# Value heads copied by the Scalar engine straight from PSUM into the padded VH and VL operands, replacing a staging buffer and its DMAs

A Trainium2 kernel in raw Bass, reviewed for correctness before it was run.

## The reference

~~~python
import numpy as np
import jax
import jax.numpy as jnp
def _softmax(x, axis=-1):
    return jax.nn.softmax(x, axis=axis)
def _gelu(x):
    return jax.nn.gelu(x, approximate=True)
def _silu(x):
    return jax.nn.silu(x)
def _sigmoid(x):
    return jax.nn.sigmoid(x)
def _layernorm(x, axis=-1, eps=1e-05):
    m = jnp.mean(x, axis=axis, keepdims=True)
    v = jnp.var(x, axis=axis, keepdims=True)
    return (x - m) / jnp.sqrt(v + eps)
def _scatter_add(tgt, idx, src, axis=0):
    return tgt.at[idx].add(src)
def _segment_sum(src, seg, n):
    return jax.ops.segment_sum(src, seg, n)
kernel_name = 'mk_flamingo_gated_d1_seqx_r8_ae8b08'
def setup_inputs(seed: int=0):
    np.random.seed(seed)
    _w = jnp.asarray
    def _rec_inputs():
        import jax
        import jax.numpy as jnp
        _rk = jax.random.key(seed)
        x = -0.0002928 + 1 * jax.random.normal(jax.random.fold_in(_rk, 1), (128, 64, 128), jnp.float32)
        _lenS = 64 - jax.random.randint(jax.random.fold_in(_rk, 7), (128,), 0, max(1, 64 // 4) + 1, jnp.int32)
        _lenS2 = 64 - jax.random.randint(jax.random.fold_in(_rk, 8), (128,), 0, max(1, 64 // 4) + 1, jnp.int32)
        _ctx_1024P = jax.random.normal(jax.random.fold_in(_rk, 11), (128, 16, 128), jnp.float32)
        _ctx_1024c = jax.random.dirichlet(jax.random.fold_in(_rk, 511), 0.3 * jnp.ones((16,), jnp.float32), (128, 64))
        _ctx_1024t = jnp.einsum('bsk,bkd->bsd', _ctx_1024c, _ctx_1024P)
        _ctx_1024t = _ctx_1024t * jax.lax.rsqrt(jnp.mean(jnp.square(_ctx_1024t)) + 1e-12) * 0.953939
        ctx_1024 = -1.39393e-06 + 0.999914 * (_ctx_1024t + 0.3 * jax.random.normal(jax.random.fold_in(_rk, 611), (128, 64, 128), jnp.float32))
        _validS = jnp.arange(64)[None, :] < _lenS[:, None]
        _validS2 = jnp.arange(64)[None, :] < _lenS2[:, None]
        _causal = jnp.tril(jnp.ones((64, 64), dtype=bool))
        mask_BxS2_ik0 = jnp.where(jnp.broadcast_to(_validS2[:, :], (128, 64)), 0, 1).astype(jnp.int32)
        _g = jax.random.normal(jax.random.fold_in(_rk, 9001), (2, 1), jnp.float32)
        _g = jnp.sign(_g) * jnp.maximum(jnp.abs(_g), 1.0) + (_g == 0) * 1.0
        g_xattn = _g[0]
        g_ffn = _g[1]
        return (x, ctx_1024, mask_BxS2_ik0, g_xattn, g_ffn)
    x, ctx_1024, mask_BxS2_ik0, g_xattn, g_ffn = _rec_inputs()
    def _L0_xattn_setup():
        import jax, jax.numpy as jnp
        import numpy as np
        B, S, D, H = (2, 256, 128, 16)
        DK = D // H
        SQRT_DK = DK ** 0.5
        NEG = -1000000000.0
        key = jax.random.key(seed)
        ks = jax.random.split(key, 7)
        scale = 1.0 / np.sqrt(D)
        return {'x': jax.random.normal(ks[0], (B, S, D), jnp.float32), 'encoder_output': jax.random.normal(ks[1], (B, S, D), jnp.float32), 'mask': jax.random.randint(ks[2], (B, S), 0, 2, jnp.int32), 'WQ': jax.random.normal(ks[3], (D, D), jnp.float32) * scale, 'WK': jax.random.normal(ks[4], (D, D), jnp.float32) * scale, 'WV': jax.random.normal(ks[5], (D, D), jnp.float32) * scale, 'WO': jax.random.normal(ks[6], (D, D), jnp.float32) * scale}
    _L0_xattn_all = _L0_xattn_setup()
    _L0_xattn_in = {k: v for k, v in _L0_xattn_all.items() if k in ('WQ', 'WK', 'WV', 'WO')}
    del _L0_xattn_all
    def _L0_ffn_setup():
        import jax, jax.numpy as jnp
        import numpy as np
        DIM = 128
        INTER = 128
        E = 8
        TOPK = 2
        ROUTE_SCALE = 1.0
        SHARED_INTER = 256
        B, S = (4, 256)
        def _moe_forward(x, gate_w, gate_b, w1, b1, w3, b3, w2, b2, ws1, bs1, ws3, bs3, ws2, bs2):
            Bq, Sq, D = x.shape
            xt = x.reshape(-1, D)
            logits = (xt @ gate_w.T + gate_b).astype(jnp.float32)
            scores = jax.nn.softmax(logits, axis=-1)
            top_w, top_i = jax.lax.top_k(scores, TOPK)
            weights = (top_w * ROUTE_SCALE).astype(x.dtype)
            gate_dense = jnp.sum(jax.nn.one_hot(top_i, E, dtype=x.dtype) * weights[..., None], axis=1)
            def expert(w1e, b1e, w3e, b3e, w2e, b2e):
                h = jax.nn.silu(xt @ w1e.T + b1e) * (xt @ w3e.T + b3e)
                return h @ w2e.T + b2e
            outs = jax.vmap(expert)(w1, b1, w3, b3, w2, b2)
            y = jnp.einsum('etd,te->td', outs, gate_dense)
            z = jax.nn.silu(xt @ ws1.T + bs1) * (xt @ ws3.T + bs3) @ ws2.T + bs2
            return (y + z).reshape(Bq, Sq, D)
        key = jax.random.key(seed)
        ks = jax.random.split(key, 10)
        def w(k, shape, scale=0.02):
            return jax.random.normal(k, shape, jnp.float32) * scale
        return {'x': jax.random.normal(ks[0], (B, S, DIM), jnp.float32), 'gate_w': w(ks[1], (E, DIM)), 'gate_b': jnp.zeros((E,), jnp.float32), 'w1': w(ks[2], (E, INTER, DIM)), 'b1': jnp.zeros((E, INTER), jnp.float32), 'w3': w(ks[3], (E, INTER, DIM)), 'b3': jnp.zeros((E, INTER), jnp.float32), 'w2': w(ks[4], (E, DIM, INTER)), 'b2': jnp.zeros((E, DIM), jnp.float32), 'ws1': w(ks[5], (SHARED_INTER, DIM)), 'bs1': jnp.zeros((SHARED_INTER,), jnp.float32), 'ws3': w(ks[6], (SHARED_INTER, DIM)), 'bs3': jnp.zeros((SHARED_INTER,), jnp.float32), 'ws2': w(ks[7], (DIM, SHARED_INTER)), 'bs2': jnp.zeros((DIM,), jnp.float32)}
    _L0_ffn_all = _L0_ffn_setup()
    _L0_ffn_in = {k: v for k, v in _L0_ffn_all.items() if k in ('gate_w', 'gate_b', 'w1', 'b1', 'w3', 'b3', 'w2', 'b2', 'ws1', 'bs1', 'ws3', 'bs3', 'ws2', 'bs2')}
    del _L0_ffn_all
    return {'x': x, 'ctx_1024': ctx_1024, 'mask_BxS2_ik0': mask_BxS2_ik0, 'g_xattn': g_xattn, 'g_ffn': g_ffn, 'L0_xattn_WQ': _L0_xattn_in['WQ'], 'L0_xattn_WK': _L0_xattn_in['WK'], 'L0_xattn_WV': _L0_xattn_in['WV'], 'L0_xattn_WO': _L0_xattn_in['WO'], 'L0_ffn_gate_w': _L0_ffn_in['gate_w'], 'L0_ffn_gate_b': _L0_ffn_in['gate_b'], 'L0_ffn_w1': _L0_ffn_in['w1'], 'L0_ffn_b1': _L0_ffn_in['b1'], 'L0_ffn_w3': _L0_ffn_in['w3'], 'L0_ffn_b3': _L0_ffn_in['b3'], 'L0_ffn_w2': _L0_ffn_in['w2'], 'L0_ffn_b2': _L0_ffn_in['b2'], 'L0_ffn_ws1': _L0_ffn_in['ws1'], 'L0_ffn_bs1': _L0_ffn_in['bs1'], 'L0_ffn_ws3': _L0_ffn_in['ws3'], 'L0_ffn_bs3': _L0_ffn_in['bs3'], 'L0_ffn_ws2': _L0_ffn_in['ws2'], 'L0_ffn_bs2': _L0_ffn_in['bs2']}
def reference(x, ctx_1024, mask_BxS2_ik0, g_xattn, g_ffn, L0_xattn_WQ, L0_xattn_WK, L0_xattn_WV, L0_xattn_WO, L0_ffn_gate_w, L0_ffn_gate_b, L0_ffn_w1, L0_ffn_b1, L0_ffn_w3, L0_ffn_b3, L0_ffn_w2, L0_ffn_b2, L0_ffn_ws1, L0_ffn_bs1, L0_ffn_ws3, L0_ffn_bs3, L0_ffn_ws2, L0_ffn_bs2):
    import jax
    import jax.numpy as jnp
    def _L0_xattn_ref(x, encoder_output, mask, WQ, WK, WV, WO):
        import jax, jax.numpy as jnp
        import numpy as np
        B, S, D, H = (2, 256, 128, 16)
        DK = D // H
        SQRT_DK = DK ** 0.5
        NEG = -1000000000.0
        b, s, d = x.shape
        q = (x @ WQ).reshape(b, s, H, DK).transpose(0, 2, 1, 3)
        k = (encoder_output @ WK).reshape(b, s, H, DK).transpose(0, 2, 1, 3)
        v = (encoder_output @ WV).reshape(b, s, H, DK).transpose(0, 2, 1, 3)
        scores = jnp.einsum('bhqd,bhkd->bhqk', q, k) / SQRT_DK
        future = jnp.triu(jnp.ones((s, s), jnp.int32), 1)
        m = mask[:, None, :, None] + future[None, None, :, :]
        scores = jnp.where(m != 0, NEG, scores)
        attn = jax.nn.softmax(scores, axis=-1)
        ctx = jnp.einsum('bhqk,bhkd->bqhd', attn, v).reshape(b, s, d)
        return ctx @ WO
    def _L0_ffn_ref(x, gate_w, gate_b, w1, b1, w3, b3, w2, b2, ws1, bs1, ws3, bs3, ws2, bs2):
        import jax, jax.numpy as jnp
        import numpy as np
        DIM = 128
        INTER = 128
        E = 8
        TOPK = 2
        ROUTE_SCALE = 1.0
        SHARED_INTER = 256
        B, S = (4, 256)
        def _moe_forward(x, gate_w, gate_b, w1, b1, w3, b3, w2, b2, ws1, bs1, ws3, bs3, ws2, bs2):
            Bq, Sq, D = x.shape
            xt = x.reshape(-1, D)
            logits = (xt @ gate_w.T + gate_b).astype(jnp.float32)
            scores = jax.nn.softmax(logits, axis=-1)
            top_w, top_i = jax.lax.top_k(scores, TOPK)
            weights = (top_w * ROUTE_SCALE).astype(x.dtype)
            gate_dense = jnp.sum(jax.nn.one_hot(top_i, E, dtype=x.dtype) * weights[..., None], axis=1)
            def expert(w1e, b1e, w3e, b3e, w2e, b2e):
                h = jax.nn.silu(xt @ w1e.T + b1e) * (xt @ w3e.T + b3e)
                return h @ w2e.T + b2e
            outs = jax.vmap(expert)(w1, b1, w3, b3, w2, b2)
            y = jnp.einsum('etd,te->td', outs, gate_dense)
            z = jax.nn.silu(xt @ ws1.T + bs1) * (xt @ ws3.T + bs3) @ ws2.T + bs2
            return (y + z).reshape(Bq, Sq, D)
        return _moe_forward(x, gate_w, gate_b, w1, b1, w3, b3, w2, b2, ws1, bs1, ws3, bs3, ws2, bs2)
    x = x + jnp.tanh(g_xattn[0]) * _L0_xattn_ref(_layernorm(x, axis=-1), ctx_1024, mask_BxS2_ik0, L0_xattn_WQ, L0_xattn_WK, L0_xattn_WV, L0_xattn_WO)
    x = x + jnp.tanh(g_ffn[0]) * _L0_ffn_ref(_layernorm(x, axis=-1), L0_ffn_gate_w, L0_ffn_gate_b, L0_ffn_w1, L0_ffn_b1, L0_ffn_w3, L0_ffn_b3, L0_ffn_w2, L0_ffn_b2, L0_ffn_ws1, L0_ffn_bs1, L0_ffn_ws3, L0_ffn_bs3, L0_ffn_ws2, L0_ffn_bs2)
    return x
_drawn_inputs = setup_inputs
def setup_inputs(seed=0):
    import zlib
    import numpy as np
    out = dict(_drawn_inputs(seed))
    spreads = {'L0_ffn_gate_b': (0.0, 0.609),
     'L0_ffn_b1': (0.0, 0.8),
     'L0_ffn_b3': (0.0, 0.8),
     'L0_ffn_b2': (0.0, 0.417),
     'L0_ffn_bs1': (0.0, 0.8),
     'L0_ffn_bs3': (0.0, 0.8),
     'L0_ffn_bs2': (0.0, 0.431)}
    factors = {'L0_ffn_gate_w': 3.433,
     'L0_ffn_w1': 8.0,
     'L0_ffn_w3': 8.0,
     'L0_ffn_w2': 8.0,
     'L0_ffn_ws1': 7.084,
     'L0_ffn_ws3': 7.091,
     'L0_ffn_ws2': 6.442}
    for name, (base, spread) in spreads.items():
        noise = np.random.default_rng([zlib.crc32(name.encode()), seed]).standard_normal(out[name].shape)
        drawn = base * np.exp(spread * noise) if base else spread * noise
        out[name] = jnp.asarray(drawn.astype(out[name].dtype))
    for name, factor in factors.items():
        out[name] = (out[name] * factor).astype(out[name].dtype)
    return out
~~~

## The kernel before

This version passed the check below.

Parts that the change does not touch are left out, as marked.

~~~python
import concourse.bass as bass
from concourse import mybir
from contextlib import ExitStack
BATCH, SEQ, DIM, HEADS = 128, 64, 128, 16
DK = DIM // HEADS
EXPERTS, INTER, TOPK, SHARED = 8, 128, 2, 256
TOKENS = BATCH * SEQ
TILE = 128
TILES = TOKENS // TILE
UT = 2
UNITS = TILES // UT
UTOK = UT * TILE
UB = UTOK // SEQ
HALF = SEQ // 2
NEG = -1.0e30
EPS = 1e-5
SCORE_SCALE = float(DK) ** -0.5
HG = 4
VC = DK + 1
SETUP = 13
GROUP_UNITS = (4,) * 7 + (2, 1, 1)
GT = UT * max(GROUP_UNITS)
STAGES = 3
ROW = DIM + 2
ETILE = 256
REGION = TOKENS + ETILE
SPARE = EXPERTS * REGION
ETILES = (TOPK * TOKENS // ETILE + EXPERTS - 1 + 1) // 2 * 2
SPARES = ETILES - TOPK * TOKENS // ETILE
PADS = EXPERTS + SPARES
WROW = 3 * INTER + 2 + DIM
EARLY = 6
SLOTS = 8
CG = 4
class Group:
    def __init__(self, k, first, units):
        self.k, self.first, self.units = k, first, units
# ... lines 38 to 47 left out
GROUPS = all_groups()
GROUP_OF = [g for g in GROUPS for _ in range(g.units)]
ENDING = {g.last: g for g in GROUPS}
# ... lines 51 to 56 left out
class Links:
    def __init__(self, engine, sem):
        self.engine, self.sem, self.count = engine, sem, 0
    def done(self, ins):
        ins.then_inc(self.sem, 1)
        self.count += 1
    def wait(self, apart=False):
        if apart:
            wait_apart(self.engine, (self.sem, self.count))
        else:
            self.engine.wait_ge(self.sem, self.count)
def wait_apart(engine, *waits):
    for s, v in waits:
# ... lines 70 to 76 left out
def build_program(nc, x, inputs_t, mask, mask_low, attention_w, shared_w, experts, consts, dest_rows, pad_rows, out):
    f32, bf16, i32, u32 = mybir.dt.float32, mybir.dt.bfloat16, mybir.dt.int32, mybir.dt.uint32
    ALU, ACT, AX = mybir.AluOpType, mybir.ActivationFunctionType, mybir.AxisListType
    routed = nc.dram_tensor("routed_rows", [SPARE + SPARES * ETILE, ROW], f32, kind="Internal").ap()
    results = nc.dram_tensor("expert_results", [TOPK * TOKENS + PADS * ETILE, DIM], f32, kind="Internal").ap()
    ctx = ExitStack()
    with ctx:
        def sb(name, shape, dt=f32):
            return ctx.enter_context(nc.sbuf_tensor(name, shape, dt))
        def sem(name):
            return ctx.enter_context(nc.semaphore(name))
        X = sb("X", [128, TILES, DIM])
        X2T = sb("X2T", [128, TOKENS])
        CST = sb("CST", [128, consts.shape[1]])
        DEST = sb("DEST", [128, TOPK, TILES], i32)
# ... lines 92 to 98 left out
        IB = sb("IB", [128, 128], bf16)
        TRI = sb("TRI", [128, HALF], bf16)
        RANK = sb("RANK", [128, 128], bf16)
        ONES = sb("ONES", [128, 128], bf16)
        BASE = sb("BASE", [128, EXPERTS], bf16)
        TG = sb("TG", [128, 2])
        NM = sb("NM", [128, TILES])
        CARRY = sb("CARRY", [128, EXPERTS], bf16)
        AW = sb("AW", [128, attention_w.shape[1]])
        WQ_IN, WK, WV, WO = (AW[:, i * DIM:(i + 1) * DIM] for i in range(4))
        GW, GB = AW[:, 4 * DIM:4 * DIM + EXPERTS], AW[:, 4 * DIM + EXPERTS:4 * DIM + 2 * EXPERTS]
        GATES = AW[:, 4 * DIM + 2 * EXPERTS:4 * DIM + 2 * EXPERTS + 2]
        WQ = sb("WQ", [128, DIM])
        SW = sb("SW", [128, shared_w.shape[1]])
        WS1, WS3 = SW[:, 0:SHARED], SW[:, SHARED:2 * SHARED]
        WS2 = SW[:, 2 * SHARED:2 * SHARED + SHARED // 128 * DIM].rearrange("p (c d) -> p c d", d=DIM)
        BS = SW[:, 2 * SHARED + SHARED // 128 * DIM:2 * SHARED + SHARED // 128 * DIM + 4].rearrange("p (w c) -> p w c", w=2)
        BS2 = SW[:, 2 * SHARED + SHARED // 128 * DIM + 4:]
        MI = sb("MI", [128, TILES], i32)
        (consts_in, weights_in, mask_in, low_in, dest_in, shared_in, gates_done, setup, wq_raw, wq_done, low_done) = (sem(n) for n in (
            "consts_in", "weights_in", "mask_in", "low_in", "dest_in", "shared_in", "gates_done", "setup", "wq_raw", "wq_done", "low_done"))
        BANKS = ctx.enter_context(nc.psum_tensor("BANKS", [128, 8, 512], f32))
        PS = [BANKS[:, i, :] for i in range(8)]
        with ExitStack() as own:
            def sa(name, shape, dt=f32):
                return own.enter_context(nc.sbuf_tensor(name, shape, dt))
            LATE = sa("LATE", [128, SLOTS * 2 * WROW])
            WB = LATE[:, :].rearrange("p (s t c) -> p s t c", s=SLOTS, t=2)
            PH = LATE[:, 0:2 * HEADS * SEQ].rearrange("p (a g c) -> p a g c", a=2, g=4)
            PL = LATE[:, 2 * HEADS * SEQ:2 * HEADS * (SEQ + HALF)].rearrange("p (a g c) -> p a g c", a=2, g=4)
            LOW = LATE[:, 2 * HEADS * (SEQ + HALF):2 * HEADS * (SEQ + HALF) + UNITS * TILE]
            ST1, ST2 = sa("ST1", [128, UT, 6]), sa("ST2", [128, UT, 6])
            MV, RS, VE = sa("MV", [128, 2 * UT, 2]), sa("RS", [128, 2 * UT]), sa("VE", [128, 2 * UT])
            NB, NG = sa("NB", [128, UT]), sa("NG", [128, UT])
            RQ = sa("RQ", [128, 2, UT])
            HALFNEG, EPSV = (sa(n, [128, 2 * UT]) for n in ("HALFNEG", "EPSV"))
            XCT = sa("XCT", [128, 2, 2, UTOK])
            QK = sa("QK", [128, 2, UTOK])
            KB = sa("KB", [128, HG, UTOK])
            MX = sa("MX", [128, 2, 4, HG])
            PT = sa("PT", [128, 3, 512])
            VS = sa("VS", [128, UB * 12, VC])
            VH = sa("VH", [128, 2, 2, UB * 8, VC])
            VL = sa("VL", [128, 2, HG, UB * 4, VC])
            R = sa("R", [128, UT * HEADS])
            A = sa("A", [128, UT, DIM])
            AT = sa("AT", [128, UTOK])
            LM = sa("LM", [128, GT, 2 * EXPERTS])
            I8 = sa("I8", [128, GT, 8], u32)
            OH = sa("OH", [128, GT, TOPK, EXPERTS], bf16)
            OHS = sa("OHS", [128, GT, EXPERTS], bf16)
            CNT = sa("CNT", [128, EXPERTS])
            NL = sa("NL", [128, GT, EXPERTS + TOPK])
            EX = sa("EX", [128, GT, EXPERTS + TOPK])
            Z, RZ = sa("Z", [128, GT]), sa("RZ", [128, GT])
            OP = sa("OP", [128, GT, TOPK, EXPERTS])
            PF = sa("PF", [128, GT, TOPK])
            IDX = sa("IDX", [128, STAGES, TOPK, GT], i32)
            STAGE = sa("STAGE", [128, STAGES, TOPK, GT, ROW])
            S, T, M0, M1 = PS[0:4], PS[4:6], PS[6], PS[7]
            SCORES = BANKS[:, 0:4, :].rearrange("p g (t h k) -> p g t h k", t=UT, h=HG)
            LOGITS, RANKS = T[1][:, UTOK:UTOK + UT * EXPERTS], T[1][:, UTOK + UT * EXPERTS:UTOK + UT * EXPERTS + GT * EXPERTS]
            x_in = [sem("x_in0"), sem("x_in1")]
            t_in = [sem("t_in0"), sem("t_in1")]
            v_in = [sem("v_in0"), sem("v_in1")]
            scattered = [sem(f"scattered{b}") for b in range(STAGES)]
            stage_in = [sem(f"stage_in{b}") for b in range(STAGES)]
            (stat1, stat2, rs_done, qk_ready, qk_out, kb_in, v_ready, vs_out, s_ready, sub_done, exp_done, t_ready, pt_out,
             pv_ready, norm_done, turned, at_out, x2t_out, t1_ready, op_done, lg_done, resid, xn2_done, nl_done, e_done, w_done, oh_done,
             carry_done, idx_done, stage_dest, dve_own, pool_own) = (sem(n) for n in (
                 "stat1", "stat2", "rs_done", "qk_ready", "qk_out", "kb_in", "v_ready", "vs_out", "s_ready", "sub_done", "exp_done",
                 "t_ready", "pt_out", "pv_ready", "norm_done", "turned", "at_out", "x2t_out", "t1_ready", "op_done", "lg_done", "resid",
                 "xn2_done", "nl_done", "e_done", "w_done", "oh_done", "carry_done", "idx_done", "stage_dest",
                 "dve_own", "pool_own"))
            CI, NTI, NTF = sa("CI", [1, EXPERTS], i32), sa("NTI", [1, EXPERTS], i32), sa("NTF", [1, EXPERTS])
            UPTO, INC, SKIP = sa("UPTO", [1, EXPERTS, EXPERTS]), sa("INC", [1, EXPERTS]), sa("SKIP", [1, EXPERTS])
            PAST = sa("PAST", [1, ETILES, EXPERTS])
            PSKIP = sa("PSKIP", [1, ETILES, EXPERTS])
            EOF = sa("EOF", [1, ETILES])
            ROF, RO2 = sa("ROF", [1, ETILES]), sa("RO2", [1, ETILES])
            META = sa("META", [1, ETILES, 2], i32)
            XB = sa("XB", [128, SLOTS, 2, 2, ROW])
            XTB = XCT[:, :, :, :].rearrange("p a b c -> p a (b c)")
            SG = sa("SG", [128, 2, ETILE])
            HT = sa("HT", [128, 2, 2, ETILE])
            YB = sa("YB", [128, 2, 2, DIM])
            YW = sa("YW", [128, 2, 2, 2, DIM])
            SGS = sa("SGS", [128, 2, UTOK])
            HS = sa("HS", [128, 2, 2, UTOK])
            ZB = sa("ZB", [128, UT, DIM])
            TX, H, SH, ZP, YP = PS[0], PS[1:3], PS[3:5], PS[5], PS[6:8]
            SH_EARLY = (PS[0:2], PS[2:4])
            tiles_in = [sem(f"tiles_in{b}") for b in range(SLOTS)]
            sent = [sem(f"sent{b}") for b in range(SLOTS)]
            (count_ready, counts_known, meta_done, padded, tx_ready, tx_out, h_ready, sg_done, ht_done, y_ready, yb_done, yw_done,
             sh_ready, sgs_done, hs_done, z_ready, zb_done, x_done) = (sem(n) for n in (
                 "count_ready", "counts_known", "meta_done", "padded", "tx_ready", "tx_out", "h_ready", "sg_done", "ht_done", "y_ready",
                 "yb_done", "yw_done", "sh_ready", "sgs_done", "hs_done", "z_ready", "zb_done", "x_done"))
# ... lines 197 to 208 left out
            def tiles_of(u):
                return slice(u * UT, (u + 1) * UT)
            def slots_of(u):
                g = GROUP_OF[u]
# ... lines 213 to 218 left out
            STEPS = ETILES // 2
            OWN = (0, 1, 2, 4, 5, 6)
            OWN_LAST = (1, 2)
            TURNS = STEPS // SLOTS
            assert UNITS - EARLY == TURNS * len(OWN) + len(OWN_LAST) and len(OWN_LAST) <= STEPS % SLOTS
            WITHIN = "the expert's number is capped, and the lists and spare tiles hold every row that follows from the counts"
# ... lines 225 to 242 left out
            def _(sp):
# ... lines 244 to 252 left out
                sp.dma_start(DEST[:, :, :], dest_rows).then_inc(dest_in, 16)
                sp.wait_ge(setup, SETUP)
                def step(n):
                    f, i, u, w, v = n + 1, n, n - 1, n - 2, n - 3
                    if is_unit(f + 2):
                        sp.wait_ge(x_in[f % 2], 16 * (f // 2 + 1))
                        load_x(f + 2)
                    if is_unit(f):
                        sp.wait_ge(qk_out, f + 1)
                        if f >= 1:
                            sp.wait_ge(s_ready, f)
                        for j in range(HG):
                            sp.dma_start(KB[j::HG, j, :], QK[j::HG, 1, :]).then_inc(kb_in, 16)
                    if is_unit(f + 2):
                        sp.wait_ge(v_ready, f + 1)
                        load_t(f + 2)
                    if is_unit(w) and w in ENDING:
                        g = ENDING[w]
                        sp.wait_ge(xn2_done, w + 1)
                        sp.dma_start(STAGE[:, g.buf, 1, 0:g.tiles, 0:DIM], STAGE[:, g.buf, 0, 0:g.tiles, 0:DIM]).then_inc(stage_in[g.buf], 16)
                    if is_unit(f):
                        sp.wait_ge(vs_out, f + 1)
                        if f >= 2:
                            sp.wait_ge(pv_ready, f - 1)
                        for j in range(2):
                            rows = slice(SEQ * j, SEQ * j + SEQ)
                            sp.dma_start(VH[rows, f % 2, j, :, :], VS[rows, 0:UB * 8, :]).then_inc(v_in[f % 2], 16)
                        for j in range(HG):
                            rows = slice(HALF * j, HALF * j + HALF)
                            sp.dma_start(VL[rows, f % 2, j, :, :], VS[rows, UB * 8:, :]).then_inc(v_in[f % 2], 16)
                run(step)
                sp.dma_start(routed[SPARE:, :], pad_rows[EXPERTS * ETILE:, :]).then_inc(padded, 16)
                sp.wait_ge(counts_known, 1)
                for e in range(EXPERTS):
                    rows = sp.value_load(CI[0:1, e:e + 1], min_val=0, max_val=TOKENS)
                    sp.dma_start(routed[bass.ds(rows + e * REGION, ETILE), :], pad_rows[e * ETILE:(e + 1) * ETILE, :]).then_inc(padded, 16)
                sp.wait_ge(pv_ready, UNITS)
                sp.wait_ge(meta_done, 1)
                def expert_step(it, j):
                    if not is_step(it, j):
                        return
                    b, turn = slot(j)
                    if later(it, j, SLOTS):
                        sp.wait_ge(sent[b], 64 * (it + turn))
                    _, places = nc.values_load_multi_w_load_instructions(
                        META[0:1, bass.ds((SLOTS * it + j) * 2, 2), :], engines=[mybir.EngineType.SP], min_val=0,
                        max_val=SPARE + (SPARES - 1) * ETILE, skip_runtime_bounds_check_because=WITHIN)
# ... lines 300 to 310 left out
            def _(pe):
                pe.wait_ge(consts_in, 16)
                pe.wait_ge(weights_in, 16)
                nc.tensor.matmul(M1[:, 0:DIM], CENTRE, WQ_IN, start=True, stop=True).then_inc(wq_raw, 1)
                pe.wait_ge(wq_done, 1)
                pe.wait_ge(setup, SETUP)
                def scores(i):
                    for g in range(4):
                        nc.tensor.matmul(S[g].rearrange("p (c k) -> p c k", k=SEQ)[:, :, HALF:], IB[:, :], spread(TRI[:, :], 1, UT * HG),
                                         start=True, stop=False, skip_group_check=True)
                    for t in reversed(range(UT)):
                        for b in range(UB):
                            for g in range(4):
                                rows, cols = slice(32 * g, 32 * g + 32), slice(32 * b, 32 * b + 32)
                                k0 = 0 if t else HALF
                                last = nc.tensor.matmul(
                                    SCORES[cols, g, t, :, k0:], QK[rows, 0, t * TILE + 32 * b:t * TILE + 32 * b + 32],
                                    KB[rows, :, SEQ * b:SEQ * b + SEQ - k0], start=False, stop=True, tile_position=(32 * g, 32 * b),
                                    skip_group_check=True)
                    last.then_inc(s_ready, 1)
# ... lines 331 to 340 left out
                def values(f):
                    ctx_t = XCT[:, f % 2, 1, :]
                    wv_high = WV.rearrange("p (h j d) -> p j h d", j=2, d=DK)
                    wv_low = WV.rearrange("p (g j d) -> p j g d", j=HG, d=DK)
                    for b in range(UB):
                        for j in range(2):
                            nc.tensor.matmul(M1[SEQ * j:SEQ * j + SEQ, 64 * b:64 * b + 64], ctx_t[:, SEQ * b:SEQ * b + SEQ],
                                             wv_high[:, j], start=True, stop=True, tile_position=(0, SEQ * j), skip_group_check=True)
                    for b in range(UB):
                        for j in range(HG):
                            last = nc.tensor.matmul(M1[HALF * j:HALF * j + HALF, 64 * UB + 32 * b:64 * UB + 32 * b + 32],
                                                    ctx_t[:, SEQ * b:SEQ * b + HALF], wv_low[:, j], start=True, stop=True,
                                                    tile_position=(0, HALF * j), skip_group_check=True)
                    last.then_inc(v_ready, 1)
                def p_v(u):
                    high, low = VH[:, u % 2], VL[:, u % 2]
                    width = HEADS * VC
                    for b in range(UB):
                        q = slice(32 * b, 32 * b + 32)
                        nc.tensor.matmul(M0[q, 0:width], LOW[:, u * TILE + 32 * b:u * TILE + 32 * b + 32],
                                         high[:, :, 8 * b:8 * b + 8, :].rearrange("p j h c -> p h j c"), start=True, stop=False,
                                         tile_position=(0, 32 * b), skip_group_check=True)
                    for g in range(4):
                        for b in range(UB):
                            q = slice(32 * b, 32 * b + 32)
                            nc.tensor.matmul(M0[q, g * HG * VC:(g + 1) * HG * VC], PT[:, 2, 128 * g + 32 * b:128 * g + 32 * b + 32],
                                             low[:, :, 4 * b + g, :], start=False, stop=True, tile_position=(0, 32 * b),
                                             skip_group_check=True)
                    for hp in range(8):
                        for b in range(UB):
                            q = slice(32 * b, 32 * b + 32)
                            o = 128 * (hp % 4) + 32 * b
                            last = nc.tensor.matmul(M0[q, width + 2 * hp * VC:width + 2 * (hp + 1) * VC], PT[:, hp // 4, o:o + 32],
                                                    high[:, :, 8 * b + hp, :], start=False, stop=True, tile_position=(0, 32 * b),
                                                    skip_group_check=True)
                    last.then_inc(pv_ready, 1)
                def ranks(g):
                    c = g.tiles * EXPERTS
# ... lines 379 to 397 left out
                def step(n):
                    f, i, u, w, v = n + 1, n, n - 1, n - 2, n - 3
                    g = placing(n)
                    if is_unit(i):
                        pe.wait_ge(kb_in, 16 * HG * (i + 1))
                        pe.wait_ge(qk_out, i + 1)
                        if i >= 1:
# ... lines 405 to 414 left out
                        pe.wait_ge(lg_done, UNITS)
                    if is_unit(u):
                        turn_high(u, 1)
                    if is_unit(w):
                        pe.wait_ge(norm_done, w + 1)
                        for t in range(UT):
                            last = nc.tensor.transpose(M0[:, t * TILE:(t + 1) * TILE], A[:, t, :], ident)
                    if is_unit(v):
                        pe.wait_ge(xn2_done, v + 1)
                        for t, s in enumerate(slots_of(v)):
                            last = nc.tensor.transpose(M0[:, UTOK + t * TILE:UTOK + (t + 1) * TILE],
                                                       STAGE[:, GROUP_OF[v].buf, 0, s, 0:DIM], ident)
                    if is_unit(w) or is_unit(v):
                        last.then_inc(turned, 1)
                    if is_unit(f):
                        pe.wait_ge(t_in[f % 2], 16 * (f // 2 + 1))
                        if f >= 1:
                            pe.wait_ge(vs_out, f)
                        nc.tensor.matmul(M1[:, 0:UTOK], WQ[:, :], XCT[:, f % 2, 0, :], start=True, stop=True)
                        nc.tensor.matmul(M1[:, UTOK:2 * UTOK], WK, XCT[:, f % 2, 1, :], start=True, stop=True).then_inc(qk_ready, 1)
                    if is_unit(u):
                        pe.wait_ge(exp_done, 2 * u + 2)
                        pe.wait_ge(pt_out, 3 * u + 1)
                        turn_low(u)
                    if is_unit(f):
                        pe.wait_ge(qk_out, f + 1)
                        values(f)
                    if is_unit(u):
                        pe.wait_ge(pt_out, 3 * u + 2)
                    if g:
                        pe.wait_ge(oh_done, g.k + 1)
                        if g.k >= 1:
                            pe.wait_ge(carry_done, g.k)
                        last = ranks(g)
                    if is_unit(w):
                        pe.wait_ge(at_out, w + 1)
                        for t in range(UT):
                            last = nc.tensor.matmul(T[1][:, t * DIM:(t + 1) * DIM], AT[:, t * TILE:(t + 1) * TILE], WO, start=True,
                                                    stop=True)
                    if is_unit(v):
                        pe.wait_ge(x2t_out, v + 1)
                        for t in range(UT):
                            last = nc.tensor.matmul(LOGITS[:, t * EXPERTS:(t + 1) * EXPERTS],
                                                    X2T[:, v * UTOK + t * TILE:v * UTOK + (t + 1) * TILE], GW, start=True, stop=True)
                    if g or is_unit(w) or is_unit(v):
                        last.then_inc(t1_ready, 1)
                    if w == UNITS - 1:
                        inner_ahead(0)
                    if v == UNITS - 1:
                        inner_ahead(1)
                    if is_unit(u):
                        pe.wait_ge(pt_out, 3 * u + 3)
                        pe.wait_ge(v_in[u % 2], 16 * (2 + HG) * (u // 2 + 1))
                        if u == 0:
                            pe.wait_ge(low_done, 1)
                        p_v(u)
                run(step)
                pe.wait_ge(carry_done, len(GROUPS))
                nc.tensor.matmul(M1[:, 0:EXPERTS], ONES[:, :], CARRY[:, :], start=True, stop=True).then_inc(count_ready, 1)
                def outer(par):
                    for t in range(UT):
                        for c in range(2):
                            last = nc.tensor.matmul(ZP[:, t * DIM:(t + 1) * DIM], HS[:, par, c, t * TILE:(t + 1) * TILE],
                                                    WS2[:, c, :], start=(c == 0), stop=(c == 1))
                    last.then_inc(z_ready, 1)
                def early_step(m):
                    if 2 <= m < EARLY:
                        pe.wait_ge(hs_done, 2 * m - 2)
                        inner(SH_EARLY[m % 2], m)
                    if m >= 1:
# ... lines 485 to 530 left out
            def _(act):
# ... lines 532 to 536 left out
                nc.scalar.activation(TG[:, :], GATES, ACT.Tanh).then_inc(gates_done, 1)
                act.wait_ge(setup, SETUP)
                def copy(dst, src):
                    return nc.scalar.activation(dst, src, ACT.Copy)
                def p_out(u, c):
                    act.wait_ge(t_ready, 3 * u + c + 1)
                    if c == 0 and u >= 1:
                        act.wait_ge(pv_ready, u)
                    copy(PT[:, c, :], T[c % 2][:, :]).then_inc(pt_out, 1)
                def soften(i):
                    act.wait_ge(rs_done, stats_taken(i - 1))
# ... lines 548 to 550 left out
                def step(n):
# ... lines 552 to 557 left out
                        p_out(u, 0)
                        p_out(u, 1)
                    if is_unit(w):
                        act.wait_ge(turned, turns(n))
                        copy(AT[:, :], M0[:, 0:UTOK]).then_inc(at_out, 1)
                    if is_unit(v):
                        act.wait_ge(turned, turns(n))
                        copy(X2T[:, v * UTOK:(v + 1) * UTOK], M0[:, UTOK:2 * UTOK]).then_inc(x2t_out, 1)
                    if is_unit(f):
                        act.wait_ge(qk_ready, f + 1)
                        if f >= 1:
                            act.wait_ge(kb_in, 16 * HG * f)
                        copy(QK[:, :, :], M1.rearrange("p (a c) -> p a c", a=2)).then_inc(qk_out, 1)
                    if is_unit(u):
                        p_out(u, 2)
                    if is_unit(f):
                        act.wait_ge(v_ready, f + 1)
                        if f >= 1:
                            act.wait_ge(v_in[(f - 1) % 2], 16 * (2 + HG) * ((f - 1) // 2 + 1))
                        copy(VS[:, :, 0:DK], M1[:, 0:UB * 12 * DK].rearrange("p (h d) -> p h d", d=DK)).then_inc(vs_out, 1)
                    if is_unit(i):
                        soften(i)
                    if is_unit(w):
                        act.wait_ge(rs_done, stats_taken(n))
                        act.wait_ge(resid, w + 1)
                        o = GROUP_OF[w]
                        if w == o.first and o.k >= STAGES:
                            act.wait_ge(scattered[o.buf], rows_sent_before(o))
                        for t, s in enumerate(slots_of(w)):
                            ins = nc.scalar.activation(STAGE[:, o.buf, 0, s, 0:DIM], X[:, w * UT + t, :], ACT.Identity,
                                                       bias=NB[:, t:t + 1], scale=RS[:, UT + t:UT + t + 1])
                        ins.then_inc(xn2_done, 1)
                run(step)
                def gate(banks, m):
                    act.wait_ge(sh_ready, m + 1)
                    for c in range(2):
                        nc.scalar.activation(SGS[:, c, :], banks[0][:, c * UTOK:(c + 1) * UTOK], ACT.Silu,
# ... lines 595 to 611 left out
                            b, turn = slot(j - 3)
                            act.wait_ge(sent[b], 64 * (it + turn + 1))
                        for p in range(2):
                            act.wait_ge(yb_done, 2 * n - 1 + p)
                            for a in range(2):
                                nc.scalar.activation(YW[:, (j - 1) % 2, p, a, :], YB[:, p, a, :], ACT.Copy,
                                                     scale=XB[:, (j - 1) % SLOTS, p, a, DIM:DIM + 1]).then_inc(yw_done, 1)
                run_b(act, expert_step)
            @block.vector
            def _(dve):
                own_v = Links(dve, dve_own)
                nc.vector.memset(EPSV[:, :], EPS).then_inc(setup, 1)
                nc.vector.memset(HALFNEG[:, :], -0.5).then_inc(setup, 1)
                nc.vector.memset(CARRY[:, :], 0.0).then_inc(setup, 1)
                nc.vector.memset(KB[:, :, :], 0.0).then_inc(setup, 1)
                nc.vector.memset(VH[:, :, :, :, :], 0.0).then_inc(setup, 1)
                nc.vector.memset(VL[:, :, :, :, :], 0.0).then_inc(setup, 1)
                nc.vector.memset(VS[:, :, DK:], 1.0).then_inc(setup, 1)
                dve.wait_ge(consts_in, 16)
                for dst, name in ((IB, "ident"), (TRI, "tri"), (RANK, "rank"), (ONES, "ones"), (BASE, "base")):
                    nc.vector.tensor_copy(dst[:, :], at[name]).then_inc(setup, 1)
                dve.wait_ge(mask_in, 16)
                nc.vector.tensor_scalar(NM[:, :], MI[:, :], 0.0, SCORE_SCALE, ALU.is_equal, ALU.mult).then_inc(setup, 1)
                dve.wait_ge(wq_raw, 1)
                nc.vector.tensor_copy(WQ[:, :], M1[:, 0:DIM]).then_inc(wq_done, 1)
                dve.wait_ge(gates_done, 1)
                def statistics(u, st, mv, done):
                    for t in range(UT):
                        last = nc.vector.bn_stats(st[:, t, :], X[:, u * UT + t, :])
                    own_v.done(last)
                    own_v.wait(apart=True)
                    for t in range(UT):
                        last = nc.vector.bn_aggr(mv[:, t, :], st[:, t, :])
                    last.then_inc(done, 1)
                def softmax_shift(i):
                    own_v.done(nc.vector.tensor_reduce(out=MX[:, 1], in_=SCORES[:, :, 1], axis=AX.X, op=ALU.max))
                    own_v.wait()
                    nc.vector.tensor_tensor(PH[:, i % 2].rearrange("p g (h k) -> p g h k", h=HG), SCORES[:, :, 1],
                                            spread(MX[:, 1], 3, SEQ), ALU.subtract).then_inc(sub_done, 1)
                    own_v.done(nc.vector.tensor_reduce(out=MX[:, 0], in_=SCORES[:, :, 0, :, HALF:], axis=AX.X, op=ALU.max))
                    own_v.wait()
                    nc.vector.tensor_tensor(PL[:, i % 2].rearrange("p g (h k) -> p g h k", h=HG), SCORES[:, :, 0, :, HALF:],
                                            spread(MX[:, 0], 3, HALF), ALU.subtract).then_inc(sub_done, 1)
                def take_indices(g):
                    return nc.vector.tensor_tensor(OP[:, 0:g.tiles], OH[:, 0:g.tiles],
# ... lines 657 to 717 left out
                LISTING = (count_tiles, find_experts, list_tiles)
                def step(n):
# ... lines 720 to 735 left out
                    if is_unit(w):
                        rows = X[:, tiles_of(w), :]
                        nc.vector.scalar_tensor_tensor(
                            out=rows, in0=T[1][:, 0:UTOK].rearrange("p (t d) -> p t d", t=UT), scalar=TG[:, 0:1],
                            in1=rows, op0=ALU.mult, op1=ALU.add).then_inc(resid, 1)
                    if is_unit(w):
                        wait_apart(dve, (resid, w + 1))
# ... lines 743 to 749 left out
                    if is_unit(u):
                        dve.wait_ge(pv_ready, u + 1)
                        heads = M0[:, 0:UT * HEADS * VC].rearrange("p (h c) -> p h c", c=VC)
                        own_v.done(nc.vector.reciprocal(R[:, :], heads[:, :, DK]))
                        own_v.wait()
                        nc.vector.tensor_tensor(A[:, :, :].rearrange("p t (h c) -> p (t h) c", c=DK), heads[:, :, 0:DK],
                                                spread(R[:, :], 2, DK), ALU.mult).then_inc(norm_done, 1)
                run(step)
                dve.wait_ge(count_ready, 1)
                nc.vector.tensor_copy(CI[:, :], M1[0:1, 0:EXPERTS]).then_inc(counts_known, 1)
                def shared_inner(banks, m, par):
                    for c in range(2):
# ... lines 762 to 807 left out
            def _(pool):
# ... lines 809 to 812 left out
                pool.wait_ge(dest_in, 16)
                pool.wait_ge(setup, SETUP)
                queue = []
                def scatter(g, s, t):
# ... lines 817 to 819 left out
                def step(n):
                    f, i, u, w, v = n + 1, n, n - 1, n - 2, n - 3
                    g = placing(n)
                    if is_unit(f) or is_unit(w):
                        if is_unit(f):
                            pool.wait_ge(stat1, f + 1)
                        if is_unit(w):
                            pool.wait_ge(stat2, w + 1)
                        own = slice(0 if is_unit(f) else UT, 2 * UT if is_unit(w) else UT)
                        own_p.done(nc.gpsimd.tensor_tensor(VE[:, own], MV[:, own, 1], EPSV[:, own], ALU.add))
                        if is_unit(w):
# ... lines 831 to 871 left out
        with ExitStack() as own:
            NB = 4
            YC = own.enter_context(nc.sbuf_tensor("YC", [128, NB, TOPK, CG, DIM], f32))
            YSUM = own.enter_context(nc.sbuf_tensor("YSUM", [128, NB, CG, DIM], f32))
            y_in = [sem(f"y_in{b}") for b in range(NB)]
            ysum_done, out_ready, stored = sem("ysum_done"), sem("out_ready"), sem("stored")
            block = own.enter_context(nc.Block())
            y_tiles = results[0:TOPK * TOKENS, :].rearrange("(s p a) d -> s p a d", s=TOPK, p=128)
            CSTEPS = TILES // CG
# ... lines 881 to 912 left out
CONST_WIDTHS = (("ident", 128), ("iota8", EXPERTS), ("tri8", EXPERTS * EXPERTS), ("iota_tiles", ETILES), ("tri", HALF), ("rank", 128),
                ("ones", 128), ("base", EXPERTS), ("centre", DIM), ("key_high", 1))
def shape_constants(np):
    p = np.arange(128)
    tables = {
        "ident": np.eye(128),
        "iota8": np.tile(np.arange(EXPERTS), (128, 1)),
        "tri8": np.tile((np.arange(EXPERTS)[None, :] <= np.arange(EXPERTS)[:, None]).reshape(1, -1), (128, 1)),
        "iota_tiles": np.tile(np.arange(ETILES), (128, 1)),
        "tri": np.where(np.arange(HALF)[None, :] > p[:, None] % HALF, NEG, 0.0),
        "rank": p[:, None] < p[None, :],
        "ones": np.ones((128, 128)),
        "base": (p[:, None] == 0) * np.arange(EXPERTS)[None, :] * REGION,
        "centre": np.eye(DIM) - 1.0 / DIM,
        "key_high": p[:, None] % SEQ >= HALF,
    }
    consts = np.concatenate([tables[n].astype(np.float32) for n, _ in CONST_WIDTHS], axis=1)
# ... lines 930 to 933 left out
def by_halves(a):
    return a.reshape(UNITS, UB, UT, HALF, -1).transpose(0, 2, 1, 3, 4)
def kernel(**inputs):
    import numpy as np
# ... lines 938 to 953 left out
    def heads_apart(a):
        return np.asarray(a).reshape(DIM, HEADS // HG, HG, DK).transpose(0, 1, 3, 2).reshape(DIM, DIM)
    attention_w = np.concatenate([heads_apart(inputs["L0_xattn_" + n]) for n in ("WQ", "WK")]
                                 + [np.asarray(inputs["L0_xattn_" + n]) for n in ("WV", "WO")]
# ... lines 958 to 967 left out
    for name, a in arrays.items():
        a = np.ascontiguousarray(np.asarray(a))
        feed["in_" + name] = a
        args[name] = nc.dram_tensor("in_" + name, a.shape, mybir.dt.from_np(a.dtype), kind="ExternalInput").ap()
    args["out"] = nc.dram_tensor("out", (TILE, TILES, DIM), mybir.dt.float32, kind="ExternalOutput").ap()
    build_program(nc, **args)
    r = run_bass_kernel_spmd(nc, [feed], core_ids=[0])
    rows = np.asarray(r.results[0]["out"]).reshape(UB, HALF, UNITS, UT, DIM)
    return np.ascontiguousarray(rows.transpose(2, 0, 3, 1, 4)).reshape(BATCH, SEQ, DIM)
~~~

## The change

The version removes the VS staging tile and the six SBUF-to-SBUF DMAs per unit that spread it into the block-structured VH and VL operands. The Scalar engine now evacuates each partition block of bank M1 directly into its place in VH or VL, with six copies per unit that each raise `vs_out`. The ones columns that yield the softmax denominators are written once into both buffers of VH and VL at setup, after the zero fill. The saving is DMA latency and queue work between the value projection and the P·V matmuls.

~~~diff
--- before.py
+++ after.py
@@ -16,9 +16,9 @@
 EPS = 1e-5
 SCORE_SCALE = float(DK) ** -0.5
 HG = 4
 VC = DK + 1
-SETUP = 13
+SETUP = 18
 GROUP_UNITS = (4,) * 7 + (2, 1, 1)
 GT = UT * max(GROUP_UNITS)
 STAGES = 3
 ROW = DIM + 2
@@ -136,9 +136,8 @@
             QK = sa("QK", [128, 2, UTOK])
             KB = sa("KB", [128, HG, UTOK])
             MX = sa("MX", [128, 2, 4, HG])
             PT = sa("PT", [128, 3, 512])
-            VS = sa("VS", [128, UB * 12, VC])
             VH = sa("VH", [128, 2, 2, UB * 8, VC])
             VL = sa("VL", [128, 2, HG, UB * 4, VC])
             R = sa("R", [128, UT * HEADS])
             A = sa("A", [128, UT, DIM])
@@ -159,9 +158,8 @@
             SCORES = BANKS[:, 0:4, :].rearrange("p g (t h k) -> p g t h k", t=UT, h=HG)
             LOGITS, RANKS = T[1][:, UTOK:UTOK + UT * EXPERTS], T[1][:, UTOK + UT * EXPERTS:UTOK + UT * EXPERTS + GT * EXPERTS]
             x_in = [sem("x_in0"), sem("x_in1")]
             t_in = [sem("t_in0"), sem("t_in1")]
-            v_in = [sem("v_in0"), sem("v_in1")]
             scattered = [sem(f"scattered{b}") for b in range(STAGES)]
             stage_in = [sem(f"stage_in{b}") for b in range(STAGES)]
             (stat1, stat2, rs_done, qk_ready, qk_out, kb_in, v_ready, vs_out, s_ready, sub_done, exp_done, t_ready, pt_out,
              pv_ready, norm_done, turned, at_out, x2t_out, t1_ready, op_done, lg_done, resid, xn2_done, nl_done, e_done, w_done, oh_done,
@@ -269,18 +267,8 @@
                     if is_unit(w) and w in ENDING:
                         g = ENDING[w]
                         sp.wait_ge(xn2_done, w + 1)
                         sp.dma_start(STAGE[:, g.buf, 1, 0:g.tiles, 0:DIM], STAGE[:, g.buf, 0, 0:g.tiles, 0:DIM]).then_inc(stage_in[g.buf], 16)
-                    if is_unit(f):
-                        sp.wait_ge(vs_out, f + 1)
-                        if f >= 2:
-                            sp.wait_ge(pv_ready, f - 1)
-                        for j in range(2):
-                            rows = slice(SEQ * j, SEQ * j + SEQ)
-                            sp.dma_start(VH[rows, f % 2, j, :, :], VS[rows, 0:UB * 8, :]).then_inc(v_in[f % 2], 16)
-                        for j in range(HG):
-                            rows = slice(HALF * j, HALF * j + HALF)
-                            sp.dma_start(VL[rows, f % 2, j, :, :], VS[rows, UB * 8:, :]).then_inc(v_in[f % 2], 16)
                 run(step)
                 sp.dma_start(routed[SPARE:, :], pad_rows[EXPERTS * ETILE:, :]).then_inc(padded, 16)
                 sp.wait_ge(counts_known, 1)
                 for e in range(EXPERTS):
@@ -428,9 +416,9 @@
                         last.then_inc(turned, 1)
                     if is_unit(f):
                         pe.wait_ge(t_in[f % 2], 16 * (f // 2 + 1))
                         if f >= 1:
-                            pe.wait_ge(vs_out, f)
+                            pe.wait_ge(vs_out, 6 * f)
                         nc.tensor.matmul(M1[:, 0:UTOK], WQ[:, :], XCT[:, f % 2, 0, :], start=True, stop=True)
                         nc.tensor.matmul(M1[:, UTOK:2 * UTOK], WK, XCT[:, f % 2, 1, :], start=True, stop=True).then_inc(qk_ready, 1)
                     if is_unit(u):
                         pe.wait_ge(exp_done, 2 * u + 2)
@@ -463,9 +451,9 @@
                     if v == UNITS - 1:
                         inner_ahead(1)
                     if is_unit(u):
                         pe.wait_ge(pt_out, 3 * u + 3)
-                        pe.wait_ge(v_in[u % 2], 16 * (2 + HG) * (u // 2 + 1))
+                        pe.wait_ge(vs_out, 6 * (u + 1))
                         if u == 0:
                             pe.wait_ge(low_done, 1)
                         p_v(u)
                 run(step)
@@ -571,11 +559,17 @@
                     if is_unit(u):
                         p_out(u, 2)
                     if is_unit(f):
                         act.wait_ge(v_ready, f + 1)
-                        if f >= 1:
-                            act.wait_ge(v_in[(f - 1) % 2], 16 * (2 + HG) * ((f - 1) // 2 + 1))
-                        copy(VS[:, :, 0:DK], M1[:, 0:UB * 12 * DK].rearrange("p (h d) -> p h d", d=DK)).then_inc(vs_out, 1)
+                        if f >= 2:
+                            act.wait_ge(pv_ready, f - 1)
+                        for j in range(2):
+                            rows = slice(SEQ * j, SEQ * j + SEQ)
+                            copy(VH[rows, f % 2, j, :, 0:DK], M1[rows, 0:UB * 8 * DK].rearrange("p (h d) -> p h d", d=DK)).then_inc(vs_out, 1)
+                        for j in range(HG):
+                            rows = slice(HALF * j, HALF * j + HALF)
+                            copy(VL[rows, f % 2, j, :, 0:DK],
+                                 M1[rows, UB * 8 * DK:UB * 12 * DK].rearrange("p (h d) -> p h d", d=DK)).then_inc(vs_out, 1)
                     if is_unit(i):
                         soften(i)
                     if is_unit(w):
                         act.wait_ge(rs_done, stats_taken(n))
@@ -625,9 +619,13 @@
                 nc.vector.memset(CARRY[:, :], 0.0).then_inc(setup, 1)
                 nc.vector.memset(KB[:, :, :], 0.0).then_inc(setup, 1)
                 nc.vector.memset(VH[:, :, :, :, :], 0.0).then_inc(setup, 1)
                 nc.vector.memset(VL[:, :, :, :, :], 0.0).then_inc(setup, 1)
-                nc.vector.memset(VS[:, :, DK:], 1.0).then_inc(setup, 1)
+                wait_apart(dve, (setup, 7))
+                for j in range(2):
+                    nc.vector.memset(VH[SEQ * j:SEQ * j + SEQ, :, j, :, DK:], 1.0).then_inc(setup, 1)
+                for j in range(HG):
+                    nc.vector.memset(VL[HALF * j:HALF * j + HALF, :, j, :, DK:], 1.0).then_inc(setup, 1)
                 dve.wait_ge(consts_in, 16)
                 for dst, name in ((IB, "ident"), (TRI, "tri"), (RANK, "rank"), (ONES, "ones"), (BASE, "base")):
                     nc.vector.tensor_copy(dst[:, :], at[name]).then_inc(setup, 1)
                 dve.wait_ge(mask_in, 16)
~~~

## The check

The check is the build for the chip, then a run in the instruction-level simulator with its race detector on. The run must end, and the outputs must be finite and agree with the reference within bounds. The ways it can end:

A. it passes
B. a data race: two accesses to the same memory (SBUF, PSUM or DRAM) that nothing orders, a PSUM bank conflict among them
C. a semaphore race: a wait that different increments can meet, or an increment or clear that is not ordered with a wait and can change what the wait sees
D. deadlock or hang: instructions wait on each other for ever, whether the build finds the cycle, the simulator stops, or the run times out
E. NaN or inf turns up in an output or on the way
F. wrong values: finite, but they differ from the reference by more than the check allows
G. a read of memory that was never written or still holds another tile's data, or an access out of bounds
H. the build refuses the kernel: no space, an operand or instruction that the hardware rules do not allow, or a check of the builder such as low-precision accumulation
I. the chip stops the program with an error

## The review, before the run

**Setup on the Vector engine (least trust).** The new ones memsets overlap the zero fills of VH and VL, so a wait between them is right in principle. The Trainium skill (VectorE: DVE Perf Modes) says the drain between Vector instructions does not by itself make dependent accesses safe.

The line is `wait_apart(dve, (setup, 7))`. The increments of `setup` issued ahead of it in the Vector stream are:
- EPSV: 1
- HALFNEG: 2
- CARRY: 3
- KB: 4
- VH: 5
- VL: 6

The seventh used to be `memset(VS[:, :, DK:], 1.0)`, which this change deletes. The next increment is the first ones memset, which stands behind the wait.

Another engine could only help if it also raised `setup`. The totals speak against that. The old count is 7 memsets + 5 table copies + NM = 13, the old SETUP. The new count is 6 + 2 + 4 + 5 + 1 = 18, the new SETUP. Both are exactly the Vector engine's own increments.

`wait_apart` takes plain target values. `Links.wait` passes it the same `(self.sem, self.count)` that it gives to `wait_ge`, and `wait_apart(dve, (resid, w + 1))` matches one increment per unit. The Vector engine therefore waits for 7 while the semaphore stays at 6.

SP, PE, ScalarE and GpSimd each contain `wait_ge(setup, SETUP)`. PE is held even earlier at `wq_done`, which the Vector engine raises later in its stream. Nothing can move after the initial loads.

**Rest of the change, supposing the setup wait were met.**
- `vs_out`: two VH copies and four VL copies give 6 per unit, all from one in-order engine. PE waits `6 * f` before it overwrites M1 and `6 * (u + 1)` before `p_v(u)`. Both are consistent.
- Reuse of VH/VL: buffer `f % 2` was last read by `p_v(f - 2)`, whose completion makes `pv_ready` equal to f − 1. ScalarE waits for exactly that when `f >= 2`.
- Cycle check in step n: ScalarE's copy of f = n + 1 waits for `p_v(n - 1)`, at the end of PE's step n. That matmul group needs `vs_out` 6n, reached in ScalarE's step n − 2, and `pt_out` 3u + 3, raised by `p_out(u, 2)` just before. There is no cycle.
- M1: the copies wait for `v_ready`. The next Q/K matmuls wait for `vs_out`. Bank accesses by the two engines are ordered.
- Shapes: UB is 4. VH takes 64 partitions × 32 × 8 from columns 0–255. VL takes 32 partitions × 16 × 8 from columns 256–383. This matches the layout written by `values`.
- Partition starts are 0/64 and 0/32/64/96, equal on source and destination.
- Contents: off-block areas stay zero from the full memsets. Column DK is 1 in both buffers, and copies write only `0:DK`, so the ones survive.
- `v_in` and VS have no remaining use in the visible text. SBUF use falls by 48 × 9 × 4 = 1728 bytes per partition.
- Numerics: fp32 PSUM to fp32 SBUF, the same values as before.

The only open place is the setup wait. Its target of 7 is one more than can be delivered before it.

Chances: A 3%, B 1%, C 1%, D 92%, E 0.5%, F 0.5%, G 0.5%, H 1%, I 0.5%.

Forecast: D

## The result

The version deadlocked.

~~~text
DeadlockException: Deadlock detected!
simulate(): machine quiescent with 5 timeline(s) still parked — deadlock:
  core 0 I-11451: parked on SemWait { wait: SyncWait { sync_type: semaphore, id: 107, ant_name: Some("setup"), wait_mode: sem_ge_imm, wait_value: Some(18), wait_reg: None }, receive_overhead_ns: 8 }
  core 0 I-1747: parked on SemWait { wait: SyncWait { sync_type: semaphore, id: 109, ant_name: Some("wq_done"), wait_mode: sem_ge_imm, wait_value: Some(1), wait_reg: None }, receive_overhead_ns: 12 }
  core 0 I-59: parked on SemWait { wait: SyncWait { sync_type: semaphore, id: 107, ant_name: Some("setup"), wait_mode: sem_ge_imm, wait_value: Some(18), wait_reg: None }, receive_overhead_ns: 0 }
  core 0 I-7796: parked on SemWait { wait: SyncWait { sync_type: semaphore, id: 107, ant_name: Some("setup"), wait_mode: sem_ge_imm, wait_value: Some(18), wait_reg: None }, receive_overhead_ns: 4 }
  core 0 I-9315: parked on SemWait { wait: SyncWait { sync_type: semaphore, id: 107, ant_name: Some("setup"), wait_mode: sem_ge_imm, wait_value: Some(7), wait_reg: None }, receive_overhead_ns: 11 }
  Core 0: DVE waits for an instruction of its own.
  Core 0: DVE is stuck at I-9315 (EventSemaphore, just before kernel.py:625): setup (Sem107) is 6 and must be >= 7. DVE I-9316 (Memset, kernel.py:625) would add 1, but comes 1 instruction after this wait, on the same engine; 11 more instructions would add to it.
  Core 0: SP is stuck at I-59 (EventSemaphore, just before kernel.py:243): setup (Sem107) is 6 and must be >= 18. DVE I-9316 (Memset, kernel.py:625) would add 1, but comes 1 instruction after I-9315, where DVE is stuck; 11 more instructions would add to it.
  Core 0: PE is stuck at I-1747 (EventSemaphore, just before kernel.py:421): wq_done (Sem109) is 0 and must be >= 1. DVE I-9331 (TensorCopy, kernel.py:634) would add 1, but comes 13 instructions after I-9315, where DVE is stuck.
  Core 0: PL is stuck at I-11451 (EventSemaphore, just before kernel.py:827): setup (Sem107) is 6 and must be >= 18. DVE I-9316 (Memset, kernel.py:625) would add 1, but comes 1 instruction after I-9315, where DVE is stuck; 11 more instructions would add to it.
  Core 0: ACT is stuck at I-7796 (EventSemaphore, just before kernel.py:528): setup (Sem107) is 6 and must be >= 18. DVE I-9316 (Memset, kernel.py:625) would add 1, but comes 1 instruction after I-9315, where DVE is stuck; 11 more instructions would add to it.
~~~

## The repair

A later version passed the same check. Against the failing version:

~~~diff
--- before.py
+++ after.py
@@ -614,19 +614,19 @@
             @block.vector
             def _(dve):
                 own_v = Links(dve, dve_own)
                 nc.vector.memset(EPSV[:, :], EPS).then_inc(setup, 1)
                 nc.vector.memset(HALFNEG[:, :], -0.5).then_inc(setup, 1)
                 nc.vector.memset(CARRY[:, :], 0.0).then_inc(setup, 1)
                 nc.vector.memset(KB[:, :, :], 0.0).then_inc(setup, 1)
                 nc.vector.memset(VH[:, :, :, :, :], 0.0).then_inc(setup, 1)
                 nc.vector.memset(VL[:, :, :, :, :], 0.0).then_inc(setup, 1)
-                wait_apart(dve, (setup, 7))
+                wait_apart(dve, (setup, 6))
                 for j in range(2):
                     nc.vector.memset(VH[SEQ * j:SEQ * j + SEQ, :, j, :, DK:], 1.0).then_inc(setup, 1)
                 for j in range(HG):
                     nc.vector.memset(VL[HALF * j:HALF * j + HALF, :, j, :, DK:], 1.0).then_inc(setup, 1)
                 dve.wait_ge(consts_in, 16)
                 for dst, name in ((IB, "ident"), (TRI, "tri"), (RANK, "rank"), (ONES, "ones"), (BASE, "base")):
                     nc.vector.tensor_copy(dst[:, :], at[name]).then_inc(setup, 1)
                 dve.wait_ge(mask_in, 16)
                 nc.vector.tensor_scalar(NM[:, :], MI[:, :], 0.0, SCORE_SCALE, ALU.is_equal, ALU.mult).then_inc(setup, 1)
~~~

## Why

The fault is one number in the Vector engine's setup block. These lines stand in this order:

~~~python
nc.vector.memset(VL[:, :, :, :, :], 0.0).then_inc(setup, 1)
wait_apart(dve, (setup, 7))
for j in range(2):
    nc.vector.memset(VH[SEQ * j:SEQ * j + SEQ, :, j, :, DK:], 1.0).then_inc(setup, 1)
~~~

Above the wait, six instructions raise `setup`: the memsets of EPSV, HALFNEG, CARRY, KB, VH and VL. In the version before, a seventh stood there, `nc.vector.memset(VS[:, :, DK:], 1.0).then_inc(setup, 1)`. The change deleted it and put the wait and six new memsets in its place.

In code order the wait (I-9315) comes first and the ones memset that would supply the seventh increment (I-9316) comes after it, on the same engine. The Vector engine waits at I-9315 for an increment that only its own later instructions, the next one first, would give. The tool says so: "setup (Sem107) is 6 and must be >= 7", and I-9316 "comes 1 instruction after this wait, on the same engine".

The tool's count agrees with the code. I-9316 and "11 more instructions" are 12 increments after the wait. They are 2 + 4 ones memsets, 5 table copies and the NM instruction. With the 6 before the wait, they make `SETUP = 18`. The total is therefore right, and every increment comes from the Vector engine, so no other engine could have raised the count to 7.

The other four engines stop as a consequence:
- SP, ACT and PL are parked at their waits for 18.
- PE is parked earlier, at `pe.wait_ge(wq_done, 1)`. The `tensor_copy` into WQ that raises `wq_done` lies behind I-9315 in the Vector stream.

The repair changes one line, `wait_apart(dve, (setup, 7))` to `wait_apart(dve, (setup, 6))`. Exactly six increments precede the wait, so the count of 6 is met only when all six memsets have completed, the zero fills of VH and VL among them. The ones memsets overwrite parts of those two fills, so the wait still gives the order it was written for. This is a cure and does not merely silence the check, and the version with it passed.

The repair leaves everything else alone. `SETUP = 18`, the `6 * f` and `6 * (u + 1)` waits on `vs_out`, ScalarE's `pv_ready` wait and its six copies are the same in the failing and the passing version. None of them caused the deadlock. The failing run stopped before any of the new `vs_out` logic was exercised, so it is the passing run that supports those lines.

The evidence does not settle whether the check would have objected had the wait been left out altogether. That is not run. It also does not show whether the change made the kernel faster.

## On a chip

The fault would very probably hang a chip as well: the Vector engine would wait for an increment placed behind the wait in its own stream, and the execute would end in a timeout. This rests on the order of the code and on the Trainium skill (Debugging Trainium Hangs), which lists an unsatisfiable set of semaphore waits among the causes of kernel hangs; no run on a chip is shown.

## The review in hindsight

The review was right in both cause and letter. The deciding step was to number the increments ahead of `wait_apart(dve, (setup, 7))` one by one, ending at "VL: 6", and to see that the former seventh was the deleted VS memset.

It then closed a way out, an increment from another engine. It checked that the Vector engine's own increments alone make up the old 13 and the new 18. The run's figures of 6 delivered and 12 still to come match that count. Its remark that PE is held earlier, at `wq_done`, also matches the tool's message.

Its checks of `vs_out`, of the reuse of VH and VL, and of the step cycle are consistent with the repaired version, which passed with those lines unchanged.

## What to carry to other kernels

When a change removes an instruction that raises a semaphore, recount every wait on that semaphore, the intermediate thresholds as well as the final total. Here the total of 18 was correct and the wait in the middle was one too high. For a wait on an engine's own progress, count the increments that stand before it in that engine's stream, and check whether any other engine raises the same semaphore; a wait whose target is above the semaphore's starting value plus all that those can supply never completes.
